# A change to a kernel

A Trainium2 kernel in raw Bass. Each change is traced through the code before it is run; then its result is given, and at the end why.

## The inputs

The reference program's inputs, by name, type and shape:

~~~text
L0_attn_a_x: float32 [4, 1024, 256]
L0_attn_a_kernel: float32 [3, 16, 256, 64]
L0_attn_a_WO: float32 [1, 1024, 256]
L0_attn_b_w_down_q: float32 [128, 256]
L0_attn_b_w_down_kv: float32 [128, 256]
L0_attn_b_w_up_q: float32 [1024, 128]
L0_attn_b_w_up_k: float32 [1024, 128]
L0_attn_b_w_up_v: float32 [1024, 128]
L0_attn_b_w_out: float32 [256, 1024]
L0_attn_b_ln_scale: float32 [256]
L0_attn_b_ln_bias: float32 [256]
L0_ffn_w1: float32 [256, 1024]
L0_ffn_b1: float32 [1024]
L0_ffn_w2: float32 [1024, 256]
L0_ffn_b2: float32 [256]
~~~

## The kernel

This version passes the check below. Parts that the changes do not touch are left out, as marked.

~~~python
from contextlib import ExitStack
import numpy as np
import concourse.bass as bass
from concourse import mybir
F32 = mybir.dt.float32
F32R = mybir.dt.float32r
ACT = mybir.ActivationFunctionType
ALU = mybir.AluOpType
AX_X = mybir.AxisListType.X
P = 128
B, S, E = 4, 1024, 256
H, D = 16, 64
FF = 1024
TILES = B * S // P
BLOCK = 512
BLOCKS = B * S // BLOCK
BT = BLOCK // P
EC = E // P
FC = FF // P
KT = S // P
HALVES = S // BLOCK
EPS = 1e-5
PAIRS = H // 2
NPAIR = B * PAIRS
STEPS = 2 * KT
NSTEP = NPAIR * STEPS
GQ = 2
GW = GQ * P
GS = 2 * GQ
PG = STEPS // GS
NGROUP = NPAIR * PG
BODIES = NPAIR // 2
PRING = 4
NM = 4
N_LAG, T_LAG, PV_LAG, O_LAG, WO_LAG = 2, 3, 7, 11, 12
assert B % 2 == 0 and PAIRS % 2 == 0 and PG == 4 and GS == 4
def wait(eng, sem, value):
    if not isinstance(value, int) or value > 0:
        eng.wait_ge(sem, value)
def live(t, per_body, c, total):
    return not isinstance(t, int) or 0 <= per_body * t + c < total
def wait_for(eng, sem, t, per_body, c):
    wait(eng, sem, t * per_body + c)
def tile_of(tensor, index, count=1):
    return tensor[:, bass.ds(index, count), :].rearrange("p a b -> p (a b)")
def pool_round(pool, hi, src, zero):
    return pool.tensor_tensor(hi, src, zero[:].to_broadcast(list(src.shape)), ALU.add)
def split3(w_hi, w_lo):
    return (w_hi, 0), (w_lo, 0), (w_hi, 1)
class BlockNorm:
    def __init__(self, nc, ctx, name, consts):
        sb = lambda n, shape: ctx.enter_context(nc.sbuf_tensor(f"{name}_{n}", shape, F32))
        sem = lambda n: ctx.enter_context(nc.semaphore(f"{name}_{n}"))
        self.consts = consts
        self.parts = sb("parts", [P, BT, 2, 3])
        self.both, self.diff, self.sq = sb("both", [P, BT, 3]), sb("diff", [P, BT]), sb("sq", [P, BT])
        self.var = sb("var", [P, BT])
        self.ve, self.rstd, self.shift = sb("ve", [P, BT]), sb("rstd", [P, BT]), sb("shift", [P, BT])
        self.s_stats, self.s_rstd, self.s_shift = sem("s_stats"), sem("s_rstd"), sem("s_shift")
        self.s_var = sem("s_var")
# ... lines 61 to 73 left out
    def power(self, pool, t, c):
        zero, eps, minus_half = self.consts
        wait_for(pool, self.s_var, t, 8, 4 * (c + 1))
        pool.tensor_tensor(self.ve[:], self.var[:], eps[:].to_broadcast([P, BT]), ALU.add).then_inc(self.s_rstd, 1)
        wait_for(pool, self.s_rstd, t, 4, 2 * c + 1)
        pool.tensor_tensor(self.rstd[:], self.ve[:], minus_half[:].to_broadcast([P, BT]), ALU.pow).then_inc(self.s_rstd, 1)
    def shifts(self, dve, t, c):
        wait_for(dve, self.s_rstd, t, 4, 2 * c + 2)
        dve.scalar_tensor_tensor(self.shift[:], self.both[:, :, 1], -0.5, self.rstd[:],
                                 ALU.mult, ALU.mult).then_inc(self.s_shift, 1)
        wait_for(dve, self.s_shift, t, 2, c + 1)
    def apply(self, dve, j, dst, src):
        return dve.tensor_scalar(dst, src, self.rstd[:, j:j + 1], self.shift[:, j:j + 1], ALU.mult, ALU.add)
def run_bodies(eng, window, bodies, ahead):
    if ahead:
        window(eng, -1, 1)
    for u in range(2):
        window(eng, 0, u)
    with eng.Fori(1, bodies - 1) as t:
        for u in range(2):
            window(eng, t, u)
    for u in range(2):
        window(eng, bodies - 1, u)
    window(eng, bodies, 0)
def transpose_block(pe, dst, h, ident, done):
    for c in range(EC):
        for j in range(BT):
            mm = pe.transpose(dst[:, c, j * P:(j + 1) * P], h[:, j, c * P:(c + 1) * P], ident[:])
        mm.then_inc(done, 1)
def store_block(eng, scratch, t, c, src, done):
    u = c % 2
    eng.dma_start(scratch[t + c // 2, :, :, u * BLOCK:(u + 1) * BLOCK].bitcast(F32),
                 src.bitcast(F32)).then_inc(done, 16)
def features_a(nc, x_in, x, ident, consts, scratch):
    with ExitStack() as ctx:
        sb = lambda n, shape, dt=F32: ctx.enter_context(nc.sbuf_tensor(f"fa_{n}", shape, dt))
        sem = lambda n: ctx.enter_context(nc.semaphore(f"fa_{n}"))
        norm = BlockNorm(nc, ctx, "fa_n", consts)
        h = sb("h", [P, 2, BT, E])
        hT = sb("hT", [P, 2, 2 * EC, BLOCK], F32R)
        ps = ctx.enter_context(nc.psum_tensor("fa_ps", [P, 2, EC, BLOCK], F32))
        s_x, s_out = [sem("s_x0"), sem("s_x1")], [sem("s_out0"), sem("s_out1")]
        s_h, s_t, s_hi, s_lo = sem("s_h"), sem("s_t"), sem("s_hi"), sem("s_lo")
        tiles = x_in.rearrange("(n p) e -> p n e", p=P)
        def dve_window(dve, t, u):
            if live(t, 2, u, BLOCKS):
                wait_for(dve, s_x[u], t, 16, 16)
                dve.tensor_copy(h[:, u, :, :], x[:, bass.ds(t * 2 * BT + u * BT, BT), :]).then_inc(s_h, 1)
                wait_for(dve, s_h, t, 2 * (BT + 1), (BT + 1) * u + 1)
                norm.stats(dve, t, u, lambda j: h[:, u, j, :])
            if live(t, 2, u - 1, BLOCKS):
                lo(dve, t, u - 1)
            if live(t, 2, u, BLOCKS):
                norm.shifts(dve, t, u)
                for j in range(BT):
                    norm.apply(dve, j, h[:, u, j, :], h[:, u, j, :]).then_inc(s_h, 1)
        def lo(dve, t, c):
            for k in range(EC):
                wait_for(dve, s_hi, t, 2 * EC, EC * c + k + 1)
                dve.tensor_tensor(hT[:, c % 2, 2 * k + 1, :], ps[:, c % 2, k, :],
                                  hT[:, c % 2, 2 * k, :].bitcast(F32), ALU.subtract).then_inc(s_lo, 1)
        def pool_window(pool, t, u):
            if live(t, 2, u, BLOCKS):
                norm.power(pool, t, u)
        def pe_window(pe, t, u):
            if live(t, 2, u, BLOCKS):
                wait_for(pe, s_h, t, 2 * (BT + 1), (BT + 1) * (u + 1))
                wait_for(pe, s_lo, t, 2 * EC, EC * (u - 1))
                transpose_block(pe, ps[:, u, :, :], h[:, u, :, :], ident, s_t)
        def act_window(act, t, u):
            if live(t, 2, u, BLOCKS):
                wait_for(act, s_out[u], t, 16, 0)
                for k in range(EC):
                    wait_for(act, s_t, t, 2 * EC, EC * u + k + 1)
                    act.activation(hT[:, u, 2 * k, :], ps[:, u, k, :], ACT.Copy).then_inc(s_hi, 1)
            if live(t, 2, u - 1, BLOCKS):
                wait_for(act, s_lo, t, 2 * EC, EC * u)
                store_block(act, scratch, t, u - 1, hT[:, (u - 1) % 2, :, :], s_out[(u - 1) % 2])
        def sp_window(sp, t, u):
            if live(t, 2, u, BLOCKS):
                wait_for(sp, s_x[u], t, 16, 0)
                sp.dma_start(x[:, bass.ds(t * 2 * BT + u * BT, BT), :],
                             tiles[:, bass.ds(t * 2 * BT + u * BT, BT), :]).then_inc(s_x[u], 16)
        block = ctx.enter_context(nc.Block())
        @block.sync
        def _(sp):
            run_bodies(sp, sp_window, BLOCKS // 2, False)
        @block.gpsimd
        def _(pool):
            run_bodies(pool, pool_window, BLOCKS // 2, False)
        @block.vector
        def _(dve):
            run_bodies(dve, dve_window, BLOCKS // 2, False)
        @block.scalar
        def _(act):
            run_bodies(act, act_window, BLOCKS // 2, False)
            for s in s_out:
                act.wait_ge(s, 16 * BLOCKS // 2)
        @block.tensor
        def _(pe):
            run_bodies(pe, pe_window, BLOCKS // 2, False)
def ffn(nc, name, x, ident, consts, w1, b1, w2, b2, out=None, inner=None):
    with ExitStack() as ctx:
        sb = lambda n, shape, dt=F32: ctx.enter_context(nc.sbuf_tensor(f"{name}_{n}", shape, dt))
        psum = lambda n, shape: ctx.enter_context(nc.psum_tensor(f"{name}_{n}", shape, F32))
        sem = lambda n: ctx.enter_context(nc.semaphore(f"{name}_{n}"))
        LAG, GR = 3, 4
        CHUNKS = BLOCKS * FC
        norm = BlockNorm(nc, ctx, f"{name}_n", consts)
        w1r, w1h, w1l = sb("w1r", [P, EC, FF]), sb("w1h", [P, EC, FF], F32R), sb("w1l", [P, EC, FF], F32R)
        w2r, w2h, w2l = sb("w2r", [P, FC, E]), sb("w2h", [P, FC, E], F32R), sb("w2l", [P, FC, E], F32R)
        b1s, b2s = sb("b1s", [P, FC]), sb("b2s", [P, E])
        h = sb("h", [P, BT, E])
        hT = sb("hT", [P, 2, 2 * EC, BLOCK], F32R)
        g = sb("g", [P, GR, BLOCK])
        gh, gl = sb("gh", [P, GR, BLOCK], F32R), sb("gl", [P, GR, BLOCK], F32R)
        pt = psum("pt", [P, EC, BLOCK])
        pf = psum("pf", [P, 2, BLOCK])
        py = psum("py", [P, BT, BLOCK])
        s_w, s_bias, s_b = [sem("s_w1"), sem("s_w2")], sem("s_bias"), sem("s_b")
        s_whi, s_wlo = sem("s_whi"), sem("s_wlo")
        s_h, s_t, s_hi, s_lo = sem("s_h"), sem("s_t"), sem("s_hi"), sem("s_lo")
        s_f, s_g, s_gh, s_gl, s_y, s_xa = (sem(n) for n in ("s_f", "s_g", "s_gh", "s_gl", "s_y", "s_xa"))
        s_out = sem("s_out")
        xnew = sb("xnew", [P, BT, E])
        if inner is not None:
            w_down, ln_affine, scratch = inner
            norm_x, norm_h = BlockNorm(nc, ctx, f"{name}_nx", consts), BlockNorm(nc, ctx, f"{name}_nh", consts)
            xn, h2 = sb("xn", [P, BT, E]), sb("h2", [P, BT, E])
            hf = sb("hf", [P, EC, BLOCK])
            h2T, cT = sb("h2T", [P, 2 * EC, BLOCK], F32R), sb("cT", [P, 4, BLOCK], F32R)
            wdr = sb("wdr", [P, EC * 2 * P])
            wdh, wdl = sb("wdh", [P, EC, 2, P], F32R), sb("wdl", [P, EC, 2, P], F32R)
            affine = sb("affine", [P, 2 * EC])
            s_wd, s_wds = sem("s_wd"), sem("s_wds")
            s_xn, s_h2, s_t2, s_hf, s_h2hi, s_h2lo = (sem(n) for n in ("s_xn", "s_h2", "s_t2", "s_hf", "s_h2hi", "s_h2lo"))
            s_c, s_chi, s_clo = sem("s_c"), sem("s_chi"), sem("s_clo")
        s_res = sem("s_res")
        def x_tile(t, c, j):
            return tile_of(x, t * 2 * BT + c * BT + j)
        def w1_products(pe, t, c):
            f, b = c % FC, c // FC
            if f == 0:
                wait_for(pe, s_lo, t, 2 * EC, EC * (b + 1))
            wait_for(pe, s_g, t, 2 * FC, c - 1)
            cols = slice(f * P, (f + 1) * P)
            prods = [(k, w, part) for k in range(EC) for w, part in split3(w1h, w1l)]
            for i, (k, w, part) in enumerate(prods):
                mm = pe.matmul(pf[:, c % 2, :], w[:, k, cols], hT[:, b % 2, 2 * k + part, :],
                               start=i == 0, stop=i == len(prods) - 1)
            mm.then_inc(s_f, 1)
        def w2_products(pe, t, c):
            f, b = c % FC, c // FC
            if isinstance(t, int) and t == 0 and c == 0:
                pe.wait_ge(s_wlo, 4)
            wait_for(pe, s_gl, t, 2 * FC, c + 1)
# ... lines 230 to 237 left out
        def pe_window(pe, t, u):
            for s in range(FC):
                c = FC * u + s
                if live(t, 2 * FC, c, CHUNKS):
                    w1_products(pe, t, c)
                if live(t, 2 * FC, c - LAG, CHUNKS):
                    w2_products(pe, t, c - LAG)
                if s == 0 and inner is not None and live(t, 2, u - 2, BLOCKS):
                    if isinstance(t, int) and t == 1 and u == 0:
                        pe.wait_ge(s_wds, 2)
                    wait_for(pe, s_h2lo, t, 2 * EC, EC * (u - 1))
                    wait_for(pe, s_hf, t, 2 * EC, EC * (u - 1))
                    for which in range(2):
                        prods = [(k, w, part) for k in range(EC) for w, part in split3(wdh, wdl)]
                        for i, (k, w, part) in enumerate(prods):
                            mm = pe.matmul(pt[:, which, :], w[:, k, which, :], h2T[:, 2 * k + part, :],
                                           start=i == 0, stop=i == len(prods) - 1)
                        mm.then_inc(s_c, 1)
                if s == 2 and live(t, 2, u + 1, BLOCKS):
                    wait_for(pe, s_h, t, 2 * BT, BT * (u + 2))
                    if inner is not None:
                        wait_for(pe, s_clo, t, 4, 2 * (u - 1))
                    wait_for(pe, s_lo, t, 2 * EC, EC * (u + 1))
                    transpose_block(pe, pt, h, ident, s_t)
                if s == 6 and inner is not None and live(t, 2, u - 1, BLOCKS):
                    wait_for(pe, s_h2, t, 2 * BT, BT * u)
                    if live(t, 2, u + 1, BLOCKS):
                        wait_for(pe, s_lo, t, 2 * EC, EC * (u + 2))
                    else:
                        wait_for(pe, s_clo, t, 4, 2 * (u - 1))
                    transpose_block(pe, pt, h2, ident, s_t2)
        def act_window(act, t, u):
            for s in range(FC):
# ... lines 271 to 280 left out
                if s == 1 and inner is not None and live(t, 2, u - 2, BLOCKS):
                    wait_for(act, s_out, t, 32, 16 * (u - 2))
                    for which in range(2):
                        wait_for(act, s_c, t, 4, 2 * (u - 2) + which + 1)
                        act.activation(cT[:, 2 * which, :], pt[:, which, :], ACT.Copy).then_inc(s_chi, 1)
                if s == 2 and live(t, 2, u + 1, BLOCKS):
                    wait_for(act, s_f, t, 2 * FC, FC * u)
                    for k in range(EC):
                        wait_for(act, s_t, t, 2 * EC, EC * (u + 1) + k + 1)
                        act.activation(hT[:, (u + 1) % 2, 2 * k, :], pt[:, k, :], ACT.Copy).then_inc(s_hi, 1)
                if s == 6 and inner is not None and live(t, 2, u - 1, BLOCKS):
                    for k in range(EC):
                        wait_for(act, s_t2, t, 2 * EC, EC * (u - 1) + k + 1)
                        wait_for(act, s_h2lo, t, 2 * EC, EC * (u - 2) + k + 1)
                        act.activation(hf[:, k, :], pt[:, k, :], ACT.Identity, bias=affine[:, EC + k:EC + k + 1],
                                       scale=affine[:, k:k + 1]).then_inc(s_hf, 1)
                    for k in range(EC):
                        wait_for(act, s_hf, t, 2 * EC, EC * (u - 1) + k + 1)
                        wait_for(act, s_c, t, 4, 2 * (u - 1))
                        act.activation(h2T[:, 2 * k, :], hf[:, k, :], ACT.Copy).then_inc(s_h2hi, 1)
        def dve_window(dve, t, u):
            for s in range(FC):
# ... lines 303 to 320 left out
                if s == 3 and live(t, 2, u + 1, BLOCKS):
                    for k in range(EC):
                        wait_for(dve, s_hi, t, 2 * EC, EC * (u + 1) + k + 1)
                        dve.tensor_tensor(hT[:, (u + 1) % 2, 2 * k + 1, :], pt[:, k, :],
                                          hT[:, (u + 1) % 2, 2 * k, :].bitcast(F32), ALU.subtract).then_inc(s_lo, 1)
                if s == LAG and live(t, 2, u - 1, BLOCKS):
                    wait_for(dve, s_b, t, 2, u)
# ... lines 328 to 333 left out
                    if inner is not None:
                        wait_for(dve, s_xa, t, 2 * BT, BT * u)
                        norm_x.stats(dve, t, u - 1, lambda j: xnew[:, j, :])
                if inner is None or not live(t, 2, u - 1, BLOCKS):
                    continue
                if s == LAG + 1:
# ... lines 340 to 354 left out
        def pool_window(pool, t, u):
# ... lines 356 to 360 left out
            if live(t, 2, u - 1, BLOCKS):
                dst = x[:, bass.ds(t * 2 * BT + (u - 1) * BT, BT), :]
                if inner is not None:
                    norm_x.power(pool, t, u - 1)
                    norm_h.power(pool, t, u - 1)
                    wait_for(pool, s_xn, t, 2 * BT, BT * u)
                    pool.tensor_tensor(dst, xnew[:], xn[:], ALU.add).then_inc(s_res, 1)
                elif out is None:
                    wait_for(pool, s_xa, t, 2 * BT, BT * u)
                    pool.tensor_copy(dst, xnew[:]).then_inc(s_res, 1)
        def sp_window(sp, t, u):
            if out is not None and live(t, 2, u - 1, BLOCKS):
                tiles = out.rearrange("(n p) e -> p n e", p=P)
                wait_for(sp, s_xa, t, 2 * BT, BT * u)
                sp.dma_start(tiles[:, bass.ds(t * 2 * BT + (u - 1) * BT, BT), :], xnew[:]).then_inc(s_res, 16)
            if inner is not None and live(t, 2, u - 2, BLOCKS):
                wait_for(sp, s_clo, t, 4, 2 * (u - 1))
                store_block(sp, scratch, t, u - 2, cT[:], s_out)
        block = ctx.enter_context(nc.Block())
        @block.sync
        def _(sp):
            sp.dma_start(b1s[:], b1).then_inc(s_bias, 16)
            sp.dma_start(b2s[:], b2.partition_broadcast(P)).then_inc(s_bias, 16)
            sp.dma_start(w1r[:], w1.rearrange("(c p) f -> p c f", p=P)).then_inc(s_w[0], 16)
            sp.dma_start(w2r[:], w2.rearrange("(c p) f -> p c f", p=P)).then_inc(s_w[1], 16)
            if inner is not None:
                sp.dma_start(wdr[:], w_down).then_inc(s_wd, 16)
                sp.dma_start(affine[:], ln_affine).then_inc(s_wd, 16)
            run_bodies(sp, sp_window, BLOCKS // 2, True)
            if out is not None:
                sp.wait_ge(s_res, 16 * BLOCKS)
            if inner is not None:
                sp_window(sp, BLOCKS // 2, 1)
                sp.wait_ge(s_out, 16 * BLOCKS)
        def halves(w):
            n = w.shape[1] // 2
            return [w[:, i * n:(i + 1) * n, :].rearrange("p a b -> p (a b)") for i in range(2)]
        @block.gpsimd
        def _(pool):
            pool.wait_ge(s_bias, 32)
            pool_window(pool, -1, 1)
            if inner is not None:
                flat = lambda w: w[:].rearrange("p a b c -> p (a b c)")
                pool.wait_ge(s_wd, 32)
                pool_round(pool, flat(wdh), wdr[:], consts[0]).then_inc(s_wds, 1)
                pool.wait_ge(s_wds, 1)
                pool.tensor_tensor(flat(wdl), wdr[:], flat(wdh).bitcast(F32), ALU.subtract).then_inc(s_wds, 1)
            run_bodies(pool, pool_window, BLOCKS // 2, False)
        @block.scalar
        def _(act):
            act_window(act, -1, 1)
            for s, hi, raw in ((s_w[0], w1h, w1r), (s_w[1], w2h, w2r)):
                act.wait_ge(s, 16)
                for a, b in zip(halves(hi), halves(raw)):
                    act.activation(a, b, ACT.Copy).then_inc(s_whi, 1)
            act.wait_ge(s_bias, 32)
            if inner is not None:
                act.wait_ge(s_wd, 32)
            run_bodies(act, act_window, BLOCKS // 2, False)
            if inner is not None:
                act_window(act, BLOCKS // 2, 1)
        @block.vector
        def _(dve):
            dve_window(dve, -1, 1)
            n = 0
            for hi, lo, raw in ((w1h, w1l, w1r), (w2h, w2l, w2r)):
                for a, b, c in zip(halves(lo), halves(raw), halves(hi)):
                    n += 1
                    dve.wait_ge(s_whi, n)
                    dve.tensor_tensor(a, b, c.bitcast(F32), ALU.subtract).then_inc(s_wlo, 1)
            run_bodies(dve, dve_window, BLOCKS // 2, False)
            if inner is not None:
                dve_window(dve, BLOCKS // 2, 1)
        @block.tensor
        def _(pe):
            pe_window(pe, -1, 1)
            pe.wait_ge(s_wlo, 2)
            run_bodies(pe, pe_window, BLOCKS // 2, False)
            if inner is not None:
                pe_window(pe, BLOCKS // 2, 1)
def attention(nc, name, x, ident, zero, scratch, w_qk, w_v, w_out, scale, rope):
    with ExitStack() as ctx:
        sb = lambda n, shape, dt=F32: ctx.enter_context(nc.sbuf_tensor(f"{name}_{n}", shape, dt))
        psum = lambda n, shape: ctx.enter_context(nc.psum_tensor(f"{name}_{n}", shape, F32))
        sem = lambda n: ctx.enter_context(nc.semaphore(f"{name}_{n}"))
        WC, VC = w_qk.shape[2], w_v.shape[2]
        VW = 2 * P
        NQ = 4
        if rope is None:
            unit_steps, v_steps = {1: 0, 2: 1, 3: 2, 5: 3}, {7: 0, 9: 1, 10: 2, 11: 3}
        else:
            unit_steps, v_steps = {1: 0, 3: 1, 6: 2, 9: 3}, {11: 0, 13: 1, 14: 2, 15: 3}
            convert_steps = {5: 0, 7: 1, 10: 2, 13: 3}
        hT = sb("hT", [P, 4, S], F32R)
        wraw, woraw = sb("wraw", [P, WC]), sb("woraw", [P, E])
        wh, wl = sb("wh", [P, 2, WC], F32R), sb("wl", [P, 2, WC], F32R)
        wvraw, wvh, wvl = sb("wvraw", [P, VC]), sb("wvh", [P, VC], F32R), sb("wvl", [P, VC], F32R)
        woh, wol = sb("woh", [P, 2, E], F32R), sb("wol", [P, 2, E], F32R)
        nat_h, nat_l = sb("nat_h", [P, 2, BLOCK], F32R), sb("nat_l", [P, 2, BLOCK], F32R)
        q_h = sb("q_h", [P, 2, 2, S], F32R)
        q_l = sb("q_l", [P, 2, 2, S], F32R)
        k_s = sb("k_s", [P, 2, 2, S], F32R)
        v = sb("v", [P, 2, KT, P])
        v_next = sb("v_next", [P, KT, P])
        p = sb("p", [P, PRING, S])
        pT = sb("pT", [P, 2, 2, KT, GW])
        nmax = sb("nmax", [P, NM])
        rsum, rinv = sb("rsum", [P, NM]), sb("rinv", [P, NM])
        o_h, o_l = sb("o_h", [P, 2, GW], F32R), sb("o_l", [P, 2, GW], F32R)
        if rope is not None:
            cos_t, sin_t = sb("cos_t", [P, S]), sb("sin_t", [P, S])
            plain, partner = sb("plain", [P, 2, BLOCK]), sb("partner", [P, 2, BLOCK])
            rot_a, rot_b, rot = sb("rot_a", [P, BLOCK]), sb("rot_b", [P, BLOCK]), sb("rot", [P, BLOCK])
        ps_s = psum("ps_s", [P, 2, S])
        ps_t = psum("ps_t", [P, 2, 4, P])
        ps_o = psum("ps_o", [P, BLOCK])
        ps_m = psum("ps_m", [P, BLOCK])
        s_ht, s_raw, s_rawo = sem("s_ht"), sem("s_raw"), sem("s_rawo")
        s_rope = sem("s_rope")
        s_wsplit, s_wosplit = sem("s_wsplit"), sem("s_wosplit")
        s_proj, s_nat = sem("s_proj"), sem("s_nat")
        s_plain, s_swap = sem("s_plain"), [sem("s_swap0"), sem("s_swap1")]
        s_rot_a, s_rot_b, s_rot = sem("s_rot_a"), sem("s_rot_b"), sem("s_rot")
        s_rawv, s_wvsplit = sem("s_rawv"), sem("s_wvsplit")
        s_vp, s_v, s_vmove = sem("s_vp"), sem("s_v"), sem("s_vmove")
        s_stack = [sem("s_stack0"), sem("s_stack1")]
        s_scores, s_max, s_exp, s_tr, s_tev = (sem(n) for n in ("s_scores", "s_max", "s_exp", "s_tr", "s_tev"))
        s_recip, s_norm, s_pv, s_oh, s_ol = (sem(n) for n in ("s_recip", "s_norm", "s_pv", "s_oh", "s_ol"))
        s_wo, s_x = sem("s_wo"), sem("s_x")
        QD, KD = 8, 4
        SD = 16 * (QD + KD)
        VMOVE = 8
        def users(t, u):
            for s in range(STEPS):
                c = STEPS * u + s
                if s % GS == 0:
                    g = (c - WO_LAG) // GS
                    if live(t, 2 * PG, g, NGROUP):
                        yield s, (s_x, 2 * PG, g + 1)
                elif s in unit_steps and live(t, 2, u + 1, NPAIR):
                    j = unit_steps[s]
                    if rope is not None:
                        yield s, (s_plain, 2 * NQ, NQ * (u + 1) + j + 1)
                    else:
                        yield s, (s_nat, 2 * 8, 8 * (u + 1) + 2 * j + 2)
                elif u == 1 and s in v_steps and live(t, 1, 1, BODIES):
                    yield s, (s_v, 8, 8 + 2 * v_steps[s] + 2)
        def wait_ps_m(pe, t, u, s):
            last = None
            for at, (sm, per_body, c) in users(t, u):
                if at >= s:
                    break
                last = (sm, per_body, c)
            if last is None:
                tt, uu = (t, 0) if u == 1 else (t - 1, 1)
                for at, (sm, per_body, c) in users(tt, uu):
                    last = (sm, per_body, c if u == 1 else c - per_body)
            if last is not None:
                wait_for(pe, last[0], t, last[1], last[2])
# ... lines 520 to 534 left out
        def transposes(pe, t, c):
            wait_for(pe, s_norm, t, 2 * STEPS, c + 1)
            for h in range(2):
                wait_for(pe, s_tev, t, 4 * STEPS, 2 * c + h - 1)
                for k in range(4):
                    kt = 4 * h + k
                    mm = pe.transpose(ps_t[:, h, k, :], p[:, c % PRING, kt * P:(kt + 1) * P], ident[:])
                mm.then_inc(s_tr, 1)
        def pv(pe, t, g, j):
            pair = g // PG
            if j == 0:
                wait_for(pe, s_tev, t, 4 * STEPS, 2 * GS * (g + 1))
                wait_for(pe, s_ol, t, 2 * PG, g)
                if pair % 2 == 0:
                    wait_for(pe, s_v, t, 8, 8 * (pair // 2 + 1))
                else:
                    wait_for(pe, s_vmove, t, 1, pair // 2 + 1)
            for kt in range(2 * j, 2 * j + 2):
                for head in range(2):
                    rows = slice(D * head, D * (head + 1))
                    mm = pe.matmul(ps_o[rows, 0:GW], v[:, pair % 2, kt, rows], pT[:, g % 2, head, kt, :],
                                   start=kt == 0, stop=kt == KT - 1)
            if j == GS - 1:
                mm.then_inc(s_pv, 1)
        def out_project(pe, t, u, s, g):
            wait_for(pe, s_ol, t, 2 * PG, g + 1)
            wait_for(pe, s_wosplit, t, 4, 2 * (g // PG + 1))
            wait_ps_m(pe, t, u, s)
            par = (g // PG) % 2
            for qi in range(GQ):
                rows = slice(qi * P, (qi + 1) * P)
                for n, (o, w) in enumerate(((o_h, woh), (o_h, wol), (o_l, woh))):
                    mm = pe.matmul(ps_m[:, qi * E:(qi + 1) * E], o[:, g % 2, rows], w[:, par, :],
                                   start=n == 0, stop=n == 2)
            mm.then_inc(s_wo, 1)
        def project_qk(pe, t, u, s, j):
            pair = u + 1
            if j == 0:
                wait_for(pe, s_ht, t, 16, 16 * (pair // 2 + 1))
                wait_for(pe, s_wsplit, t, 4, 2 * (pair + 1))
            wait_ps_m(pe, t, u, s)
            par = pair % 2
            which, half = j // 2, j % 2
            if rope is not None:
                blocks = [(which, 2 * which)]
            else:
                blocks = [(2 * which + c, 2 * c) for c in range(EC)]
            cols = slice(half * BLOCK, (half + 1) * BLOCK)
            prods = [(wb, fb, w, f) for wb, fb in blocks for w, f in ((wh, 0), (wh, 1), (wl, 0))]
            for n, (wb, fb, w, f) in enumerate(prods):
                mm = pe.matmul(ps_m[:, :], w[:, par, wb * P:(wb + 1) * P], hT[:, fb + f, cols],
                               start=n == 0, stop=n == len(prods) - 1)
            mm.then_inc(s_proj, 1)
        def project_v(pe, t, u, s, j):
            if j == 0:
                wait_for(pe, s_wvsplit, t, 2, 2 * 2)
            wait_ps_m(pe, t, u, s)
            blocks = [(0, 2)] if rope is not None else [(c, 2 * c) for c in range(EC)]
            prods = [(wb, fb, w, f) for wb, fb in blocks for w, f in ((wvh, 0), (wvh, 1), (wvl, 0))]
            for i in range(2):
                kt = 2 * j + i
                for n, (wb, fb, w, f) in enumerate(prods):
                    mm = pe.matmul(ps_m[:, i * VW:(i + 1) * VW], hT[:, fb + f, kt * P:(kt + 1) * P],
                                   w[:, wb * VW:(wb + 1) * VW], start=n == 0, stop=n == len(prods) - 1)
            mm.then_inc(s_vp, 1)
        def pe_window(pe, t, u):
            for s in range(STEPS):
                c = STEPS * u + s
                if live(t, 2 * STEPS, c, NSTEP):
                    scores(pe, t, c)
                if live(t, 2 * STEPS, c - T_LAG, NSTEP):
                    transposes(pe, t, c - T_LAG)
                g = (c - WO_LAG) // GS
                if s % GS == 0 and live(t, 2 * PG, g, NGROUP):
                    out_project(pe, t, u, s, g)
                if s in unit_steps and live(t, 2, u + 1, NPAIR):
                    project_qk(pe, t, u, s, unit_steps[s])
                if u == 1 and s in v_steps and live(t, 1, 1, BODIES):
                    project_v(pe, t, u, s, v_steps[s])
                g, j = (c - PV_LAG) // GS, (c - PV_LAG) % GS
                if live(t, 2 * PG, g, NGROUP):
                    pv(pe, t, g, j)
        def convert(dve, t, u, jj, src):
            pair, which, half = u + 1, jj // 2, jj % 2
            wait_for(dve, s_stack[half], t, 2 * SD, SD * pair + (16 * QD if which else 0))
            mul = scale if which == 0 else 1.0
            dve.tensor_scalar(nat_h[:, half, :], src, mul, None, ALU.mult).then_inc(s_nat, 1)
            wait_for(dve, s_nat, t, 16, 8 * pair + 2 * jj + 1)
            dve.scalar_tensor_tensor(nat_l[:, half, :], src, mul, nat_h[:, half, :].bitcast(F32),
                                     ALU.mult, ALU.subtract).then_inc(s_nat, 1)
        def dve_window(dve, t, u):
            for s in range(STEPS):
# ... lines 627 to 641 left out
                if live(t, 2 * STEPS, n, NSTEP):
                    wait_for(dve, s_recip, t, 2 * STEPS, n + 1)
                    dve.tensor_scalar(p[:, n % PRING, :], p[:, n % PRING, :], rinv[:, n % NM:n % NM + 1], None,
                                      ALU.mult).then_inc(s_norm, 1)
                if u == 0 and s == VMOVE and live(t, 1, 0, BODIES):
                    wait_for(dve, s_pv, t, 2 * PG, 0)
                    wait_for(dve, s_v, t, 8, 8)
                    dve.tensor_copy(v[:, 1, :, :], v_next[:]).then_inc(s_vmove, 1)
                if rope is not None and s in convert_steps and live(t, 2, u + 1, NPAIR):
                    jj = convert_steps[s]
                    wait_for(dve, s_rot, t, 8, 4 * (u + 1) + jj + 1)
                    convert(dve, t, u, jj, rot[:])
                if s in unit_steps and rope is None and live(t, 2, u + 1, NPAIR):
                    wait_for(dve, s_proj, t, 2 * NQ, NQ * (u + 1) + unit_steps[s] + 1)
                    convert(dve, t, u, unit_steps[s], ps_m[:, :])
                if s - 1 in unit_steps and rope is not None and live(t, 2, u + 1, NPAIR):
                    j = unit_steps[s - 1]
                    unit, half = NQ * (u + 1) + j, j % 2
                    cols = slice(half * BLOCK, (half + 1) * BLOCK)
                    wait_for(dve, s_plain, t, 2 * NQ, unit + 1)
                    wait_for(dve, s_rot, t, 2 * NQ, unit)
                    dve.tensor_tensor(rot_a[:], plain[:, half, :], cos_t[:, cols], ALU.mult).then_inc(s_rot_a, 1)
                if u == 1 and s in v_steps and live(t, 1, 1, BODIES):
                    j = v_steps[s]
                    wait_for(dve, s_vp, t, 4, 4 + j + 1)
                    src = ps_m[:, :].rearrange("p (a b) -> p a b", b=VW)
                    wait_for(dve, s_pv, t, 2 * PG, PG)
                    dve.tensor_copy(v[:, 0, 2 * j:2 * j + 2, :], src[:, :, 0:P]).then_inc(s_v, 1)
                    wait_for(dve, s_vmove, t, 1, 1)
                    dve.tensor_copy(v_next[:, 2 * j:2 * j + 2, :], src[:, :, P:VW]).then_inc(s_v, 1)
                g = (c - WO_LAG) // GS
                if s % GS == 0 and live(t, 2 * PG, g, NGROUP):
                    wait_for(dve, s_wo, t, 2 * PG, g + 1)
                    body = t if g >= 0 else t - 1
                    tile = (body // (PAIRS // 2)) * KT + GQ * (g % PG)
                    xs = tile_of(x, tile, GQ)
                    dve.tensor_tensor(xs, xs, ps_m[:, :], ALU.add).then_inc(s_x, 1)
        def act_window(act, t, u):
            for s in range(STEPS):
                c = STEPS * u + s
                if s - 1 in unit_steps and rope is not None and live(t, 2, u + 1, NPAIR):
                    j = unit_steps[s - 1]
                    unit, half = NQ * (u + 1) + j, j % 2
# ... lines 685 to 708 left out
        def split_qk(pool, t, par, pair):
            wait_for(pool, s_raw, t, 32, 16 * (pair + 1))
            wait_for(pool, s_proj, t, 2 * NQ, NQ * (pair - 1))
            pool_round(pool, wh[:, par, :], wraw[:], zero).then_inc(s_wsplit, 1)
            wait_for(pool, s_wsplit, t, 4, 2 * pair + 1)
            pool.tensor_tensor(wl[:, par, :], wraw[:], wh[:, par, :].bitcast(F32),
                               ALU.subtract).then_inc(s_wsplit, 1)
        def split_v(pool, t, body):
            wait_for(pool, s_rawv, t, 16, 16 * (body + 1))
            wait_for(pool, s_vp, t, 4, 4 * body)
            pool_round(pool, wvh[:], wvraw[:], zero).then_inc(s_wvsplit, 1)
            wait_for(pool, s_wvsplit, t, 2, 2 * body + 1)
            pool.tensor_tensor(wvl[:], wvraw[:], wvh[:].bitcast(F32), ALU.subtract).then_inc(s_wvsplit, 1)
        def pool_window(pool, t, u):
            for s in range(STEPS):
# ... lines 724 to 739 left out
                if s == 11 and live(t, 2, u + 1, NPAIR):
                    pair = u + 1
                    wait_for(pool, s_rawo, t, 32, 16 * (pair + 1))
                    wait_for(pool, s_wo, t, 2 * PG, PG * (pair - 1))
                    pool_round(pool, woh[:, pair % 2, :], woraw[:], zero).then_inc(s_wosplit, 1)
                    wait_for(pool, s_wosplit, t, 4, 2 * pair + 1)
                    pool.tensor_tensor(wol[:, pair % 2, :], woraw[:], woh[:, pair % 2, :].bitcast(F32),
                                       ALU.subtract).then_inc(s_wosplit, 1)
        def pair_of_batch(t, pair):
            return ((t + pair // 2) % (PAIRS // 2)) * 2 + pair % 2
        def swap(sp, t, pair, jj):
            half, unit = jj % 2, NQ * pair + jj
            wait_for(sp, s_plain, t, 2 * NQ, unit + 1)
            for row in range(2):
                sp.dma_start(partner[row::2, half, :], plain[1 - row::2, half, :]).then_inc(s_swap[half], 16)
        def stack(sp, t, pair, jj):
            par, which, half = pair % 2, jj // 2, jj % 2
            cols = slice(half * BLOCK, (half + 1) * BLOCK)
            wait_for(sp, s_nat, t, 16, 8 * pair + 2 * jj + 2)
            parts = [(q_h, nat_h, nat_h), (q_l, nat_l, nat_l)] if which == 0 else [(k_s, nat_h, nat_l)]
            for dst, top, bottom in parts:
                for head in range(2):
                    rows = slice(D * head, D * (head + 1))
                    for r, src in ((0, top), (D, bottom)):
                        sp.dma_start(dst[r:r + D, par, head, cols].bitcast(F32),
                                     src[rows, half, :].bitcast(F32)).then_inc(s_stack[half], 16)
        def reload(sp, t):
            if live(t, 1, 1, BODIES):
                source = (t + 1) // (PAIRS // 2)
                wait_for(sp, s_proj, t, 2 * NQ, 2 * NQ)
                sp.dma_start(hT[:].bitcast(F32), scratch[source].bitcast(F32)).then_inc(s_ht, 16)
        def sp_window(sp, t, u):
            if live(t, 2, u + 2, NPAIR):
                source = pair_of_batch(t, u + 2)
                wait_for(sp, s_wsplit, t, 4, 2 * (u + 2))
                sp.dma_start(wraw[:], w_qk[source]).then_inc(s_raw, 16)
            if u == 0 and live(t, 1, 1, BODIES):
                source = (t + 1) % (PAIRS // 2)
                wait_for(sp, s_wvsplit, t, 2, 2)
                sp.dma_start(wvraw[:], w_v[source]).then_inc(s_rawv, 16)
            if live(t, 2, u + 1, NPAIR):
                pair = u + 1
                source = pair_of_batch(t, pair)
                wait_for(sp, s_wosplit, t, 4, 2 * pair)
                sp.dma_start(woraw[:], w_out[source]).then_inc(s_rawo, 16)
                if rope is None:
                    for jj in range(NQ):
                        stack(sp, t, pair, jj)
                else:
                    for jj in range(NQ + 1):
                        if jj < NQ:
                            swap(sp, t, pair, jj)
                        if jj == NQ - 1 and u == 0:
                            reload(sp, t)
                        if jj > 0:
                            stack(sp, t, pair, jj - 1)
                if rope is None and u == 0:
                    reload(sp, t)
        block = ctx.enter_context(nc.Block())
        @block.sync
        def _(sp):
            sp.dma_start(hT[:].bitcast(F32), scratch[0].bitcast(F32)).then_inc(s_ht, 16)
            sp.dma_start(wraw[:], w_qk[0]).then_inc(s_raw, 16)
            sp.dma_start(wvraw[:], w_v[0]).then_inc(s_rawv, 16)
            if rope is not None:
                sp.dma_start(cos_t[:], rope[0]).then_inc(s_rope, 16)
                sp.dma_start(sin_t[:], rope[1]).then_inc(s_rope, 16)
            run_bodies(sp, sp_window, BODIES, True)
        @block.gpsimd
        def _(pool):
            split_qk(pool, 0, 0, 0)
            split_v(pool, 0, 0)
            run_bodies(pool, pool_window, BODIES, True)
        @block.vector
        def _(dve):
            if rope is not None:
                dve.wait_ge(s_rope, 32)
            run_bodies(dve, dve_window, BODIES, True)
        @block.scalar
        def _(act):
            run_bodies(act, act_window, BODIES, True)
        @block.tensor
        def _(pe):
            run_bodies(pe, pe_window, BODIES, True)
def hybrid_stack(nc, x_in, wa_qk, wa_v, wa_out, wb_down, ln_affine, wb_qk, wb_v, wb_out, rope, w1, b1, w2, b2, out):
    feat_a = nc.dram_tensor("feat_a", [B, P, 4, S], F32R).ap()
    feat_b = nc.dram_tensor("feat_b", [B, P, 4, S], F32R).ap()
    with ExitStack() as ctx:
        x = ctx.enter_context(nc.sbuf_tensor("x", [P, TILES, E], F32))
        ident = ctx.enter_context(nc.sbuf_tensor("ident", [P, P], F32))
        zero, eps, minus_half = (ctx.enter_context(nc.sbuf_tensor(n, [P, 1], F32))
                                 for n in ("zero", "eps", "minus_half"))
        s_id = ctx.enter_context(nc.semaphore("s_id"))
        with nc.Block() as block:
            @block.gpsimd
            def _(pool):
                pool.memset(ident[:], 0.0).then_inc(s_id, 1)
                pool.wait_ge(s_id, 1)
                pool.affine_select(out=ident[:], in_=ident[:], compare_op=ALU.not_equal, fill=1.0, base=0,
                                   pattern=[[-1, P]], channel_multiplier=1).then_inc(s_id, 1)
                for tile, value in ((zero, 0.0), (eps, EPS), (minus_half, -0.5)):
                    pool.memset(tile[:], value).then_inc(s_id, 1)
                pool.wait_ge(s_id, 5)
        consts = (zero, eps, minus_half)
        features_a(nc, x_in, x, ident, consts, feat_a)
        attention(nc, "a", x, ident, zero, feat_a, wa_qk, wa_v, wa_out, 1.0 / (D * D * H), None)
        ffn(nc, "f1", x, ident, consts, w1, b1, w2, b2, inner=(wb_down, ln_affine, feat_b))
        attention(nc, "b", x, ident, zero, feat_b, wb_qk, wb_v, wb_out, 1.0 / D ** 0.5, rope)
        ffn(nc, "f2", x, ident, consts, w1, b1, w2, b2, out=out)
def rope_tables():
    inv_freq = 1.0 / 10000.0 ** (np.arange(0, D, 2, dtype=np.float32) / D)
    freqs = np.outer(np.arange(S, dtype=np.float32), inv_freq)
    cos = np.concatenate([np.cos(freqs), np.cos(freqs)], -1)[:, ::2]
    sin = np.concatenate([np.sin(freqs), np.sin(freqs)], -1)[:, ::2]
    rows = np.arange(P)
    sign = np.where(rows % 2 == 0, -1.0, 1.0).astype(np.float32)
    pick = (rows % D) // 2
    return np.ascontiguousarray(np.stack([cos.T[pick], sin.T[pick] * sign[:, None]]).astype(np.float32))
def kernel(**inputs):
    import concourse.bacc as bacc
    from concourse.bass_utils import run_bass_kernel_spmd
    g = {k: np.asarray(v) for k, v in inputs.items()}
    ka = g["L0_attn_a_kernel"].reshape(3, PAIRS, 2, EC, P, D)
    wa_qk = ka[:2].transpose(1, 4, 0, 3, 2, 5).reshape(PAIRS, P, 2 * EC * P)
    wa_v = ka[2].reshape(PAIRS // 2, 4, EC, P, D).transpose(0, 3, 2, 1, 4).reshape(PAIRS // 2, P, EC * 2 * P)
    wa_out = g["L0_attn_a_WO"][0].reshape(D, PAIRS, 2, E).transpose(1, 2, 0, 3).reshape(PAIRS, P, E)
    up = {n: g["L0_attn_b_w_up_" + n].reshape(PAIRS, P, P) for n in "qkv"}
    wb_qk = np.stack([up["q"], up["k"]], 1).transpose(0, 3, 1, 2).reshape(PAIRS, P, 2 * P)
    wb_v = up["v"].reshape(PAIRS // 2, 2 * P, P).transpose(0, 2, 1)
    wb_out = g["L0_attn_b_w_out"].T.reshape(PAIRS, P, E)
    down = np.stack([g["L0_attn_b_w_down_q"], g["L0_attn_b_w_down_kv"]])
    wb_down = down.reshape(2, P, EC, P).transpose(3, 2, 0, 1).reshape(P, EC * 2 * P)
    ln_affine = np.stack([g["L0_attn_b_ln_scale"], g["L0_attn_b_ln_bias"]]).reshape(2 * EC, P).T
    arrays = {
        "x_in": g["L0_attn_a_x"].reshape(B * S, E), "wa_qk": wa_qk, "wa_v": wa_v, "wa_out": wa_out,
        "wb_down": wb_down, "ln_affine": ln_affine, "wb_qk": wb_qk, "wb_v": wb_v, "wb_out": wb_out,
        "rope": rope_tables(), "w1": g["L0_ffn_w1"], "b1": g["L0_ffn_b1"].reshape(FC, P).T,
        "w2": g["L0_ffn_w2"], "b2": g["L0_ffn_b2"],
    }
    arrays = {k: np.ascontiguousarray(a) for k, a in arrays.items()}
    nc = bacc.Bacc("TRN2", target_bir_lowering=False, num_devices=1)
    aps = {k: nc.dram_tensor(k, a.shape, mybir.dt.from_np(a.dtype), kind="ExternalInput").ap()
           for k, a in arrays.items()}
    out = nc.dram_tensor("out", (B * S, E), F32, kind="ExternalOutput").ap()
    hybrid_stack(nc, out=out, **aps)
    r = run_bass_kernel_spmd(nc, [arrays], core_ids=[0])
    return r.results[0]["out"].reshape(B, S, E)
~~~

## The check

Each version is built for the chip and then run in the instruction-level simulator with its race detector on. The run must end, and the outputs must be finite and agree with the reference within bounds. A version can fail by a data race, a semaphore race, a deadlock, NaN or inf, wrong values, a read of memory that it has not written, or a refusal by the build. The simulator fills memory that was never written with NaN and refuses most reads of bytes that still belong to an earlier tile.

## Change 1, to the kernel above

~~~diff
--- before.py
+++ after.py
@@ -104,7 +104,10 @@
     u = c % 2
     eng.dma_start(scratch[t + c // 2, :, :, u * BLOCK:(u + 1) * BLOCK].bitcast(F32),
                  src.bitcast(F32)).then_inc(done, 16)
-def features_a(nc, x_in, x, ident, consts, scratch):
+def load_ahead(sp, scratch, ahead):
+    feat, s_feat = ahead
+    sp.dma_start(feat[:].bitcast(F32), scratch[0].bitcast(F32)).then_inc(s_feat, 16)
+def features_a(nc, x_in, x, ident, consts, scratch, ahead):
     with ExitStack() as ctx:
         sb = lambda n, shape, dt=F32: ctx.enter_context(nc.sbuf_tensor(f"fa_{n}", shape, dt))
         sem = lambda n: ctx.enter_context(nc.semaphore(f"fa_{n}"))
@@ -158,6 +161,9 @@
         @block.sync
         def _(sp):
             run_bodies(sp, sp_window, BLOCKS // 2, False)
+            for s in s_out:
+                sp.wait_ge(s, 16)
+            load_ahead(sp, scratch, ahead)
         @block.gpsimd
         def _(pool):
             run_bodies(pool, pool_window, BLOCKS // 2, False)
@@ -197,7 +203,7 @@
         s_out = sem("s_out")
         xnew = sb("xnew", [P, BT, E])
         if inner is not None:
-            w_down, ln_affine, scratch = inner
+            w_down, ln_affine, scratch, ahead = inner
             norm_x, norm_h = BlockNorm(nc, ctx, f"{name}_nx", consts), BlockNorm(nc, ctx, f"{name}_nh", consts)
             xn, h2 = sb("xn", [P, BT, E]), sb("h2", [P, BT, E])
             hf = sb("hf", [P, EC, BLOCK])
@@ -390,6 +396,8 @@
             if out is not None:
                 sp.wait_ge(s_res, 16 * BLOCKS)
             if inner is not None:
+                sp.wait_ge(s_out, 2 * 16)
+                load_ahead(sp, scratch, ahead)
                 sp_window(sp, BLOCKS // 2, 1)
                 sp.wait_ge(s_out, 16 * BLOCKS)
         def halves(w):
@@ -438,7 +446,7 @@
             run_bodies(pe, pe_window, BLOCKS // 2, False)
             if inner is not None:
                 pe_window(pe, BLOCKS // 2, 1)
-def attention(nc, name, x, ident, zero, scratch, w_qk, w_v, w_out, scale, rope):
+def attention(nc, name, x, ident, zero, scratch, ahead, w_qk, w_v, w_out, scale, rope):
     with ExitStack() as ctx:
         sb = lambda n, shape, dt=F32: ctx.enter_context(nc.sbuf_tensor(f"{name}_{n}", shape, dt))
         psum = lambda n, shape: ctx.enter_context(nc.psum_tensor(f"{name}_{n}", shape, F32))
@@ -451,7 +459,7 @@
         else:
             unit_steps, v_steps = {1: 0, 3: 1, 6: 2, 9: 3}, {11: 0, 13: 1, 14: 2, 15: 3}
             convert_steps = {5: 0, 7: 1, 10: 2, 13: 3}
-        hT = sb("hT", [P, 4, S], F32R)
+        v_steps_first = {2: 0, 4: 1, 5: 2, 8: 3} if rope is not None else v_steps
         wraw, woraw = sb("wraw", [P, WC]), sb("woraw", [P, E])
         wh, wl = sb("wh", [P, 2, WC], F32R), sb("wl", [P, 2, WC], F32R)
         wvraw, wvh, wvl = sb("wvraw", [P, VC]), sb("wvh", [P, VC], F32R), sb("wvl", [P, VC], F32R)
@@ -475,7 +483,8 @@
         ps_t = psum("ps_t", [P, 2, 4, P])
         ps_o = psum("ps_o", [P, BLOCK])
         ps_m = psum("ps_m", [P, BLOCK])
-        s_ht, s_raw, s_rawo = sem("s_ht"), sem("s_raw"), sem("s_rawo")
+        hT, s_ht = ahead
+        s_raw, s_rawo = sem("s_raw"), sem("s_rawo")
         s_rope = sem("s_rope")
         s_wsplit, s_wosplit = sem("s_wsplit"), sem("s_wosplit")
         s_proj, s_nat = sem("s_proj"), sem("s_nat")
@@ -490,6 +499,8 @@
         QD, KD = 8, 4
         SD = 16 * (QD + KD)
         VMOVE = 8
+        def v_at(t):
+            return v_steps_first if isinstance(t, int) and t < 0 else v_steps
         def users(t, u):
             for s in range(STEPS):
                 c = STEPS * u + s
@@ -503,8 +514,8 @@
                         yield s, (s_plain, 2 * NQ, NQ * (u + 1) + j + 1)
                     else:
                         yield s, (s_nat, 2 * 8, 8 * (u + 1) + 2 * j + 2)
-                elif u == 1 and s in v_steps and live(t, 1, 1, BODIES):
-                    yield s, (s_v, 8, 8 + 2 * v_steps[s] + 2)
+                elif u == 1 and s in v_at(t) and live(t, 1, 1, BODIES):
+                    yield s, (s_v, 8, 8 + 2 * v_at(t)[s] + 2)
         def wait_ps_m(pe, t, u, s):
             last = None
             for at, (sm, per_body, c) in users(t, u):
@@ -609,8 +620,8 @@
                     out_project(pe, t, u, s, g)
                 if s in unit_steps and live(t, 2, u + 1, NPAIR):
                     project_qk(pe, t, u, s, unit_steps[s])
-                if u == 1 and s in v_steps and live(t, 1, 1, BODIES):
-                    project_v(pe, t, u, s, v_steps[s])
+                if u == 1 and s in v_at(t) and live(t, 1, 1, BODIES):
+                    project_v(pe, t, u, s, v_at(t)[s])
                 g, j = (c - PV_LAG) // GS, (c - PV_LAG) % GS
                 if live(t, 2 * PG, g, NGROUP):
                     pv(pe, t, g, j)
@@ -661,8 +672,8 @@
                     wait_for(dve, s_plain, t, 2 * NQ, unit + 1)
                     wait_for(dve, s_rot, t, 2 * NQ, unit)
                     dve.tensor_tensor(rot_a[:], plain[:, half, :], cos_t[:, cols], ALU.mult).then_inc(s_rot_a, 1)
-                if u == 1 and s in v_steps and live(t, 1, 1, BODIES):
-                    j = v_steps[s]
+                if u == 1 and s in v_at(t) and live(t, 1, 1, BODIES):
+                    j = v_at(t)[s]
                     wait_for(dve, s_vp, t, 4, 4 + j + 1)
                     src = ps_m[:, :].rearrange("p (a b) -> p a b", b=VW)
                     wait_for(dve, s_pv, t, 2 * PG, PG)
@@ -798,7 +809,6 @@
         block = ctx.enter_context(nc.Block())
         @block.sync
         def _(sp):
-            sp.dma_start(hT[:].bitcast(F32), scratch[0].bitcast(F32)).then_inc(s_ht, 16)
             sp.dma_start(wraw[:], w_qk[0]).then_inc(s_raw, 16)
             sp.dma_start(wvraw[:], w_v[0]).then_inc(s_rawv, 16)
             if rope is not None:
@@ -825,6 +835,8 @@
     feat_a = nc.dram_tensor("feat_a", [B, P, 4, S], F32R).ap()
     feat_b = nc.dram_tensor("feat_b", [B, P, 4, S], F32R).ap()
     with ExitStack() as ctx:
+        feat = ctx.enter_context(nc.sbuf_tensor("feat", [P, 4, S], F32R))
+        ahead_a, ahead_b = ((feat, ctx.enter_context(nc.semaphore(n))) for n in ("s_feat_a", "s_feat_b"))
         x = ctx.enter_context(nc.sbuf_tensor("x", [P, TILES, E], F32))
         ident = ctx.enter_context(nc.sbuf_tensor("ident", [P, P], F32))
         zero, eps, minus_half = (ctx.enter_context(nc.sbuf_tensor(n, [P, 1], F32))
@@ -841,10 +853,10 @@
                     pool.memset(tile[:], value).then_inc(s_id, 1)
                 pool.wait_ge(s_id, 5)
         consts = (zero, eps, minus_half)
-        features_a(nc, x_in, x, ident, consts, feat_a)
-        attention(nc, "a", x, ident, zero, feat_a, wa_qk, wa_v, wa_out, 1.0 / (D * D * H), None)
-        ffn(nc, "f1", x, ident, consts, w1, b1, w2, b2, inner=(wb_down, ln_affine, feat_b))
-        attention(nc, "b", x, ident, zero, feat_b, wb_qk, wb_v, wb_out, 1.0 / D ** 0.5, rope)
+        features_a(nc, x_in, x, ident, consts, feat_a, ahead_a)
+        attention(nc, "a", x, ident, zero, feat_a, ahead_a, wa_qk, wa_v, wa_out, 1.0 / (D * D * H), None)
+        ffn(nc, "f1", x, ident, consts, w1, b1, w2, b2, inner=(wb_down, ln_affine, feat_b, ahead_b))
+        attention(nc, "b", x, ident, zero, feat_b, ahead_b, wb_qk, wb_v, wb_out, 1.0 / D ** 0.5, rope)
         ffn(nc, "f2", x, ident, consts, w1, b1, w2, b2, out=out)
 def rope_tables():
     inv_freq = 1.0 / 10000.0 ** (np.arange(0, D, 2, dtype=np.float32) / D)
~~~

### Trace

1. The diff, in order.
 - `load_ahead`: new DMA from `scratch[0]` to `feat`, +16 on `s_feat`.
 - `features_a`: SP waits 16 on each `s_out`, then calls `load_ahead`.
 - `ffn`: `inner` gains `ahead`; SP waits `s_out` 32, then `load_ahead`, before the last window.
 - `attention`: `hT` and `s_ht` now come from `ahead`; the first load is removed.
 - `v_steps_first = {2: 0, 4: 1, 5: 2, 8: 3}` with rope, and `v_at(t)`; used in `users`, `pe_window`, `dve_window`, all around bank `ps_m`.
 - `hybrid_stack`: outer `feat` and two semaphores, with the calls passing them.

2. `load_ahead` in `features_a`. Does it read `scratch[0]` before both halves are stored? Block 0 is stored at t=0, u=1 (c=0): `scratch[0]`, columns 0:512, on `s_out[0]`. Block 1 is stored at t=1, u=0 (c=-1): `scratch[1 + -1]`, columns 512:1024, on `s_out[1]`. Block 2 also counts on `s_out[0]`, but ACT runs `wait_for(act, s_out[u], t, 16, 0)` at t=1, so its store is issued only after that semaphore holds 16. The first 16 therefore belongs wholly to block 0; likewise block 1 on `s_out[1]`. The DMA page's warning about two DMAs sharing a semaphore does not bite here. Later stores go to `scratch[1]` to `scratch[3]`, other bytes. Closed.

3. `load_ahead` in `ffn`. Stores are issued by SP, 16 each on `s_out`. Before writing `cT` for block c=u-2, ACT waits `s_out` at 16·c, and the store waits for `s_clo`, which follows that write. So stores do not overlap and 32 means blocks 0 and 1, which are `scratch[0]`. `run_bodies` ends with window (4, 0), storing block 6; the added wait is already reachable. Block 7 then goes to `scratch[3]`. Closed.

4. `feat` as `hT`. Shape `[P, 4, S]` F32R matches the former `hT`. At t=-1, u=1 the PE waits `16*(2//2+1) - 16 = 16` on `s_ht`, met by `load_ahead`. `reload` at t=0 adds 16; the PE at t=0, u=1 wants 32. A separate semaphore per attention keeps each count starting from 0. Both semaphores and the tensor live in the outer stack, so an unfinished load at the end of the earlier block keeps its bytes. The tuple generator is unpacked at once into two pairs.

5. Space, roughly, for `f1`: x 32, weights 48, `b2s` about 1, `h` 4, `hT` 16, `g`/`gh`/`gl` 24, `xnew` 4, `xn` and `h2` 8, `hf` 4, `h2T` and `cT` 16, `wd*` 6, plus `feat` 16: about 179 KiB against the 208 KiB that the Trainium skill's SBUF page calls usable. Well clear. In attention the 16 KiB merely moves outside.

6. `reload` overwriting `hT`. Could it catch a `project_v` read? It waits `s_proj` at 8t+8, the last unit of window (t, 0). The V products come earlier in PE program order, in window (t-1, 1), and the TensorE page states that matmuls complete in program order. For t=-1 the new V steps stay within that same window. Closed.

7. `v_at` in attention a. `rope is None`, so `v_steps_first` is `{7, 9, 10, 11}`: unchanged.

8. `v_at` in attention b at t=-1, u=1. The PE's `ps_m` uses, by step, are: 1 qk0, 2 v0, 3 qk1, 4 v1, 5 v2, 6 qk2, 8 v3, 9 qk3. Every one writes the single bank `ps_m`. Before each, `wait_ps_m` must wait for the previous user's reader. Does `users` list all eight?
 - `users` begins with `if s % GS == 0:` with GS = 4, and the V case is an `elif` on that chain.
 - At s=4: 4 % 4 == 0, so the first branch is taken. c = 20, g = (20-12)//4 = 2; `live(-1, 8, 2, NGROUP)` tests -8+2 = -6, false. Nothing is yielded, and the `elif` for v1 is never reached.
 - At s=8: c = 24, g = 3, -5, not live; v3 is likewise dropped.
 - The list is thus 1 plain0, 2 v0, 3 plain1, 5 v2, 6 plain2, 9 plain3.
 
 The old steps 11, 13, 14 and 15 contain no multiple of 4, so the shape of the chain did not matter there. In `pe_window` and `dve_window` the V test is a separate `if`, so v1 and v3 really are executed.

9. Step 5 on the PE. `wait_ps_m(pe, -1, 1, 5)` takes the last entry before 5: `(s_plain, 8, 4*2+1+1 = 10)`, with t=-1 giving 2. That is the evacuation of qk1 by ACT, already required before v1 at step 4. `project_v` for j=2 has no other wait, because its `s_wvsplit` wait belongs to j == 0. So v2's matmuls, with `start=True` into `ps_m[:, 0:256]` and then the other half, may follow v1's directly.

10. Does another wait hold v2 back until DVE has read v1? Between them on the PE, `scores` is not live (-32+20 and -32+21 are negative), nor are `transposes`, `pv` or `out_project`. At step 4 DVE waits `s_vp` at 4+1+1-4 = 2 and then copies `src[:, :, 0:P]` and `src[:, :, P:VW]` out of `ps_m`, signalling `s_v` 3 and 4. The PE first looks at `s_v` at step 6, through the v2 entry (8+4+2-8 = 6), after v2 was written. DVE even has `rot_a` for unit 1 ahead of that copy at step 4, waiting `s_rot` at 1, so v1's read tends to come late. Nothing orders DVE's reads of v1 before the PE's writes of v2: same bank, same partitions, same bytes. The PSUM page says a TensorE write and a VectorE access to one bank and quadrant together are a collision that the hardware does not arbitrate.

11. Step 9 repeats it: the last entry before 9 is plain2 from step 6, so qk3 may overwrite v3 while DVE still reads it. Step 6 after v2 is properly guarded.

12. Could a deadlock come first? DVE at step 4 needs rot of unit 0, which rests on plain0 and its swap; the swap's printed wait needs only qk0's evacuation. The PE at step 3 needs v0's copies, `s_v` 2, from DVE step 2. No cycle appears in the printed lines; some ACT and Pool lines are left out.

13. Weighing: loads ahead, counts, space and `hT` reuse hold up. The missing `users` entries at steps 4 and 8 leave unordered PE writes and DVE reads of `ps_m` in the prologue of attention b. Wrong V values may result, but the unordered access itself exists on every schedule and would be met first. The forecast is a data race on `ps_m`.

Verdict before the run: it fails with a data race (chance of passing: 3 in 100).

### Result

The version failed with a data race.

~~~text
PsumBankConflict: PSUM bank conflict (core 0): DVE READ(b_ps_m) and the earlier PE WRITE(b_ps_m) both use PSUM bank 7, partitions 0-31, and nothing orders them: the earlier instruction is PE instruction #11956 and engine DVE is only synchronized with PE instructions through #11954.
Prior Instruction I-11783 :  PE Matmult out=[dt.float32@b_ps_m_set:[[512, 128], [1, 256]]] in=[dt.float32r@b_wvh_set:[[256, 128], [1, 256]], dt.float32r@feat_set+3584:[[4096, 128], [1, 128]]] start_tensor_calc=False stop_tensor_calc=False tile_size=(128, 128) tile_position=(0, 0) 
Current Instruction I-9445 : DVE TensorCopy wait:S[b_s_vp]>=2 out=[dt.float32@b_v_set+256:[[2048, 128], [1, 256]]] in=[dt.float32@b_ps_m_set:[[512, 128], [256, 2], [1, 128]]]  update:S[b_s_v]++1
~~~

## Trying a fix

Steps 8 to 10 found it. DVE's copy at `b_v_set+256` (kt 2, j=1) waits `b_s_vp` 2, through PE #11954; PE #11956 reads `feat_set+3584`, part 3, kt 4, so it is v2. `users` must also yield v1 and v3, which mends step 11's repeat.

~~~diff
--- before.py
+++ after.py
@@ -505,8 +505,7 @@
             for s in range(STEPS):
                 c = STEPS * u + s
-                if s % GS == 0:
-                    g = (c - WO_LAG) // GS
-                    if live(t, 2 * PG, g, NGROUP):
-                        yield s, (s_x, 2 * PG, g + 1)
+                g = (c - WO_LAG) // GS
+                if s % GS == 0 and live(t, 2 * PG, g, NGROUP):
+                    yield s, (s_x, 2 * PG, g + 1)
                 elif s in unit_steps and live(t, 2, u + 1, NPAIR):
                     j = unit_steps[s]
~~~

At t=-1, u=1 no output group is live, so steps 4 and 8 now reach the V branch. The PE waits `s_v` 4 before v2 and 8 before qk3. DVE reaches those copies from `s_vp` 2 and 4, with rot of unit 0 resting only on earlier work. Later bodies keep their lists, and no tile grows. The left-out ACT and Pool lines could still hide a cycle or a second fault, but the printed order shows none. Chance of passing: 91 in 100.

The patched version passed the check.

The pass confirms that listing v1 and v3 closes both unordered reuses of `ps_m`; the patched version was not run on a chip. It cures the fault with only the missing waits, keeps the early V schedule and the loads ahead, and gives up no legitimate overlap. Moving the V steps off multiples of `GS` would also mend it. The forecast's "rot of unit 0" is not all: v3's copy also follows `convert` at step 7, which waits `s_rot` 2.

## Why change 1 failed

A user of `ps_m` may write only after the previous user's reader is done, and `wait_ps_m` knows only the users that `users` yields. The old V steps 11, 13, 14 and 15 hold no multiple of `GS`, which protected these lines. On a chip, by the Trainium skill's PSUM page, a TensorE write and a VectorE read on one bank and quadrant are not arbitrated; besides, v2 may overwrite v1 unread.

The trace in hindsight. Step 8 decided it, and steps 9 and 10 followed the missing entries to v2 over v1.

One phrase in step 10 is false: "The PE first looks at `s_v` at step 6". At step 3, before qk1, `wait_ps_m` takes the v0 entry, 8+0+2-8 = 2, as step 12 itself says. That wait covers only v0's two copies, so the finding stands.

Step 12 admits to left-out lines; the patched version's pass shows no deadlock from the added waits. That pass, which keeps the loads ahead, also supports steps 2 to 6 in the simulator.

To carry over. When steps of a schedule table are moved, run every new step through each place that reads the table, here `users` as well as `pe_window` and `dve_window`. An earlier branch such as `s % GS == 0` can drop a user from the guard list while its code still runs.
